# A change to a kernel

A Trainium2 kernel in raw Bass. Each change is traced through the code before it is run; then its result is given, and at the end why.

## The inputs

From the reference program:

~~~python
kernel_name = 'mk_gnn_resnorm_d4_gnn_r8_a44f54'
~~~

The reference program's inputs, by name, type and shape:

~~~text
x: float32 [6250, 128]
src: int32 [206250]
dst: int32 [206250]
edge_attr_64: float32 [206250, 64]
L0_gnn_W1: float32 [320, 128]
L0_gnn_b1: float32 [128]
L0_gnn_W2: float32 [128, 128]
L0_gnn_b2: float32 [128]
L0_gnn_U1: float32 [256, 128]
L0_gnn_c1: float32 [128]
L0_gnn_U2: float32 [128, 128]
L0_gnn_c2: float32 [128]
L0_gnn_gamma: float32 [128]
L0_gnn_beta: float32 [128]
L1_gnn_W: float32 [128, 128]
L1_gnn_att_src: float32 [4, 32]
L1_gnn_att_dst: float32 [4, 32]
L1_gnn_gat_bias: float32 [128]
L1_gnn_skip_W: float32 [128, 128]
L1_gnn_skip_b: float32 [128]
L1_gnn_ln_g: float32 [128]
L1_gnn_ln_b: float32 [128]
L2_gnn_W_src: float32 [128, 128]
L2_gnn_b_src: float32 [128]
L2_gnn_W_dst: float32 [128, 128]
L2_gnn_b_dst: float32 [128]
L2_gnn_W_val: float32 [128, 128]
L2_gnn_b_val: float32 [128]
L2_gnn_attn_l: float32 [4, 32]
L2_gnn_attn_r: float32 [4, 32]
L3_gnn_W: float32 [128, 128]
L3_gnn_att_src: float32 [8, 16]
L3_gnn_att_dst: float32 [8, 16]
L3_gnn_bias: float32 [128]
L3_gnn_gamma: float32 [128]
L3_gnn_beta: float32 [128]
~~~

## The kernel

This version passes the check below. Parts that the changes do not touch are left out, as marked.

~~~python
import concourse.bass as bass
from concourse import mybir
from contextlib import ExitStack
def gnn_program(nc, A, out):
    fp32 = mybir.dt.float32
    i32 = mybir.dt.int32
    ALU = mybir.AluOpType
    ACT = mybir.ActivationFunctionType
    AX = mybir.AxisListType
    P = 128
    N = out.shape[0]
    ED = A["edge_attr_64"].shape[0]
    K = A["src"].shape[2]
    CH = A["src"].shape[0]
    TILES = K * CH
    PAIRS = CH // 2
    GR = -(-K // 2)
    NP = A["x_cols"].shape[1]
    Q = 4
    BLK = Q * P
    NS = NP // BLK
    H, F = 8, 16
    FW = F + 1
    MW = H * FW
    SW = MW + H
    RW = SW + H
    JH = H * K
# ... lines 28 to 31 left out
    BATCH = [(0, 4), (4, 8), (8, 12), (12, K)]
    HALF = 8
# ... lines 34 to 41 left out
    with ctx:
        def sb(name, shape, dt=fp32):
            return ctx.enter_context(nc.sbuf_tensor(name, shape, dt))
# ... lines 45 to 54 left out
        rows = [dram("rows0", (NP, P))] + [dram(f"rows{l}", (NBLK * P, SW)) for l in (1, 2, 3)]
# ... lines 56 to 58 left out
        joins_all = dram("joins_all", (CH, JOIN))
        rel_all = dram("rel_all", (CH, K * P))
        acc = sb("acc", [P, NB + 2, SW])
        xT = sb("xT", [P, NP])
        G = sb("G", [P, 2, K, SW])
        msg = sb("msg", [P, 2, K, SW])
# ... lines 65 to 67 left out
        jtab = sb("jtab", [1, CH * GR], i32)
# ... lines 69 to 79 left out
        adz = part(GR * (JH + K - 1)).rearrange("p (g c) -> p g c", g=GR)
# ... lines 81 to 106 left out
        own_rows = part(3 * Q * MW).rearrange("p (r q n) -> p r q n", r=3, q=Q)
# ... lines 108 to 112 left out
        def ring(flat, at, count, width=BLK):
            return flat[:, at:at + count * width].rearrange("p (r n) -> p r n", r=count)
        lent = slice(NP - K * P, NP)
        spread = [[membT, second if l else xT[:, lent].rearrange("p (k n) -> p k n", k=K)] for l in range(4)]
# ... lines 117 to 121 left out
        assert 2 * Q * RW + 3 * BLK <= 2 * K * SW and 5 * BLK <= 2 * K * P and 3 * BLK <= K * P
# ... lines 123 to 135 left out
        iota = sb("iota", [P, P])
        number = sb("partition_numbers", [P, 1])
# ... lines 138 to 159 left out
        t_int = acc_flat[0:CH, 0:TE].bitcast(i32)
        t_flt = acc_flat[0:CH, TE:2 * TE]
        t_marks = acc_flat[0:CH, 2 * TE:2 * TE + 3 * K * P].rearrange("p (m n) -> p m n", m=3)
# ... lines 163 to 165 left out
        t_join = acc_flat[0:CH, TJ:TJ + JOIN]
        t_small = acc_flat[0:CH, TJ + JOIN:TJ + JOIN + 8 * S1].rearrange("p (m k) -> p m k", m=8)
# ... lines 168 to 173 left out
        b1rep = scratch[:, SO + 7 * P:SO + 8 * P]
        t_bias = scratch[0:1, SO + 8 * P:SO + 8 * P + 3 * RW].rearrange("p (l n) -> p l n", l=3)
        assert SO + 8 * P + 3 * RW <= 2 * K * SW
        assert TW + P <= (NB + 2) * SW
        ps = ctx.enter_context(nc.psum_tensor("ps", [P, 8, BLK], fp32))
        ps_sum = [ps[:, 2 + g // 3, (g % 3) * SW:(g % 3 + 1) * SW] for g in range(GR)]
        ps_pre = [ps[:, 0, :], ps[:, 1, :], ps[:, 5, :], ps[:, 6, :]]
        ps_sc = [ps[:, b, 0:P] for b in range(2)]
        ps_fac = ps[:, 6, 3 * P:3 * P + 2 * H]
        ps_run = ps[0:1, 6, 0:2 * H * S1]
        ps_col = ps[:, 6, 2 * P:2 * P + 2]
        ps_wgt = ps[:, 7, 0:JH]
        ps_max = ps[:, 7, P:P + JH]
        ps_iota = ps[:, 7, 3 * P:4 * P]
        ps_number = ps[:, 7, 2 * P:2 * P + 1]
        n_aggT, n_hidden, n_update, n_turned = (ps[:, k, :] for k in range(4))
        n_tab = [ps[:, 4 + k, 0:2 * RW] for k in range(2)]
        n_some = ps[0:NBLK, 4, 0:P]
        n_weighed, n_y_rows, f_relu_rows = ps[:, 0:2, :], ps[:, 6:8, :], ps[:, 4:6, :]
        loaded = sem("inputs_loaded")
        first_loaded = sem("first_inputs_loaded")
        x_loaded = [sem(f"features_loaded{k}") for k in range(4)]
        row0_stored = [sem(f"first_rows_stored{k}") for k in range(4)]
        gather_paced = sem("gather_paced")
        built = sem("constants_built")
        cleared = sem("weights_cleared")
        targets_in = sem("targets_loaded")
        step = sem("vector_setup_step")
# ... lines 202 to 207 left out
        iota_kept = sem("counts_kept")
# ... lines 209 to 213 left out
        memb_ready = chunk_sem("membership_ready")
# ... lines 215 to 218 left out
        messages = chunk_sem("messages_ready")
        summed = [chunk_sem(f"window_sums_of_part{p}_ready") for p in range(3)]
        added = [chunk_sem(f"window_sums_added{g}") for g in range(GR)]
# ... lines 222 to 236 left out
        fac_out, fac_spread, fac_used = (chunk_sem(f"factor_{w}") for w in ("turned", "spread", "applied"))
        max_first, max_ready, softened = chunk_sem("maxima_with_carry"), chunk_sem("maxima_ready"), chunk_sem("scores_softened")
        diff_ready, wgt_ready, wgt_turned = chunk_sem("differences_ready"), chunk_sem("weights_ready"), chunk_sem("weights_turned")
        maxf_ready, maxf_turned, maxf_kept = (chunk_sem(f"first_maxima_{w}") for w in ("ready", "turned", "kept"))
# ... lines 241 to 259 left out
        CHUNK_ROWS = [slice(0, CH // 16 * 16), slice(CH // 16 * 16, CH)]
# ... lines 261 to 282 left out
        def past(l, c):
            return 2 + CH * l + c
        def gpast(l, c):
            return 2 + CH * (l - 1) + c
        @block.sync
        def _(sp):
# ... lines 289 to 294 left out
            for k in range(4):
                d = slice(XP[k] * BLK, XP[k + 1] * BLK)
                load(xT[:, d], A["x_cols"][:, d], x_loaded[k])
                if k == 0:
                    load(b1rep, A["L0_gnn_b1"].rearrange("(o n) -> o n", o=1).to_broadcast([P, P]), first_loaded)
# ... lines 300 to 309 left out
            for counter in counters:
                sp.sem_inc(counter, 1)
# ... lines 312 to 330 left out
            for k, name in enumerate(REP):
                load(reps[:, k, :], A[name].rearrange("(o n) -> o n", o=1).to_broadcast([P, P]))
            load(t_skip, A["L1_gnn_skip_b"].rearrange("(o n) -> o n", o=1).to_broadcast([P, P]))
            sp.wait_ge(cleared, 1)
            for k, name in enumerate(("L1_gnn_W", "L2_gnn_W_val", "L3_gnn_W")):
                load(wext[:, k, 0:MW].rearrange("p (h f) -> p h f", h=H)[:, :, 0:F],
                     A[name].rearrange("p (h f) -> p h f", h=H))
            load(t_bias[:, 1, 0:MW].rearrange("p (h f) -> p h f", h=H)[:, :, 0:F],
# ... lines 339 to 349 left out
            def spread_targets(l, c, b):
                sp.dma_start(spread[l][b].rearrange("p k n -> p (k n)"),
                             rel_all[bass.ds(c, 1), :].to_broadcast([P, K * P])).then_inc(spread_in[b], 16)
            def load_marks(l, c, b):
                sp.dma_start(marks[0:JH, b, :], marks_all[bass.ds(c * K, K), :].unsqueeze(0)
                             .to_broadcast([H, K, 3 * P])).then_inc(marks_loaded[b], 16)
                sp.dma_start(join[0:1, b, :], joins_all[bass.ds(c, 1), :]).then_inc(marks_loaded[b], 16)
            def edges(l, c, b, h, last=False):
                if last:
                    return
                if l == 0:
                    sp.wait_ge(pre_ready[3], past(0, c))
                    spread_targets(l, c + 2, b)
                    load_edge_features(c + 2, b)
                sp.wait_ge(gathered[l // 2][b], 16 * K * (PAIRS * (l % 2) + h + 1))
                load_indices(l, c + 2, b)
                if l:
                    sp.wait_ge(dst_done, gpast(l, c))
                    spread_targets(l, c + 2, b)
                    sp.wait_ge(max_ready, gpast(l, c))
                    sp.wait_ge(maxf_ready, gpast(l, c))
                    sp.wait_ge(carry_ready, gpast(l, c))
                    load_marks(l, c + 2, b)
            def load_rows(l, s):
# ... lines 374 to 384 left out
                if l == 1:
                    sp.dma_start(own_rows[:, r, 0:n, :],
                                 rows[1][d, 0:MW].rearrange("(q p) c -> p q c", p=P)).then_inc(own_in[r], 16)
# ... lines 388 to 393 left out
            def store_table(l, s):
# ... lines 395 to 397 left out
                sp.dma_start(rows[l + 1][s * BLK:s * BLK + n * P, :].rearrange("(q p) c -> p q c", p=P),
                             tab[:, r, 0:n, 0:SW]).then_inc(stored[r], 16)
            def node_stage(l):
                sp.wait_ge(summed[2], past(l, CH - 1))
# ... lines 402 to 429 left out
            for l in range(4):
# ... lines 431 to 437 left out
                edges(l, 0, 0, 0)
                with sp.Fori(0, PAIRS - 2) as i:
                    edges(l, 2 * i + 1, 1, i)
                    edges(l, 2 * i + 2, 0, i + 1)
                edges(l, CH - 3, 1, PAIRS - 2)
                if l == 0:
                    sp.wait_ge(pre_ready[3], past(0, CH - 1))
# ... lines 445 to 458 left out
        def _(pool):
            nc.gpsimd.memset(ones[:, :], 1.0).then_inc(built, 1)
            nc.gpsimd.iota(iota[:, :], [[1, P]], base=0, channel_multiplier=0,
                           allow_small_or_imprecise_dtypes=True).then_inc(built, 1)
            nc.gpsimd.iota(number[:, :], [[0, 1]], base=0, channel_multiplier=1,
# ... lines 464 to 467 left out
            nc.gpsimd.memset(t_bias[:, :, 0:MW].rearrange("p l (h f) -> p l h f", h=H)[:, :, :, F], 1.0).then_inc(built, 1)
            pool.wait_ge(built, 5)
            pool.sem_inc(cleared, 1)
# ... lines 471 to 479 left out
                                    base=0, pattern=[[-2 * F, H // 2], [0, 2]], channel_multiplier=1).then_inc(built, 1)
            pool.wait_ge(built, 9)
            nc.gpsimd.affine_select(out=head4[:, :].rearrange("p (a b) -> p a b", b=2), in_=head4[:, :]
                                    .rearrange("p (a b) -> p a b", b=2), compare_op=ALU.is_ge, fill=0.0,
                                    base=2 * F - 1, pattern=[[2 * F, H // 2], [0, 2]],
                                    channel_multiplier=-1).then_inc(built, 1)
            nc.gpsimd.memset(minus_half[:, :], -0.5).then_inc(built, 1)
            def edges(l, c, b, h, early=False):
                pool.wait_ge(idx_loaded[b], 16 * (PAIRS * l + h + 1))
# ... lines 489 to 494 stand in the diff
                        bass.IndirectOffsetOnAxis(idx[:, b, t:t + 1], 0)).then_inc(gathered[l // 2][b], 16)
            def base_rows(l, s):
                g = NS * l + s
                n, x = QN[s], g % 3
                pool.wait_ge(x_in[x], 16 * (ring_uses(g, 3) + 1))
                if s >= 2:
                    pool.wait_ge(n_var[0], g - 1)
                if l == 0:
                    nc.gpsimd.tensor_tensor(rowsof(s_base[:, g % 2, 0:n * P]), rowsof(s_x[:, x, 0:n * P]),
                                            reps[:, 2, :].unsqueeze(1).to_broadcast([P, n, P]), ALU.add).then_inc(n_base, 1)
                else:
                    pool.wait_ge(own_in[x], 16 * (len([k for k in range(NS, g) if k % 3 == x]) + 1))
                    pool.wait_ge(n_sel, 1 if s < PART else 2)
                    nc.gpsimd.tensor_tensor(
                        s_base[:, g % 2, 0:n * P].rearrange("p (q h f) -> p q h f", q=n, h=H),
                        own_rows[:, x, 0:n, :].rearrange("p q (h f) -> p q h f", h=H)[:, :, :, 0:F],
                        shares(0, s).unsqueeze(3).to_broadcast([P, n, H, F]), ALU.mult).then_inc(n_base, 1)
            def residual_rows(l, s):
# ... lines 513 to 518 left out
                nc.gpsimd.tensor_tensor(rowsof(s_xb[:, x, 0:n * P]), rowsof(s_x[:, x, 0:n * P]),
                                        reps[:, 4 + l, :].unsqueeze(1).to_broadcast([P, n, P]), ALU.add).then_inc(n_xb, 1)
# ... lines 521 to 542 left out
            for l in range(4):
                if l:
                    pool.wait_ge(summed[2], past(l - 1, CH - 1))
# ... lines 546 to 553 left out
                for b in range(2):
                    edges(l, b, b, 0, early=True)
                with pool.Fori(0, PAIRS - 1) as i:
                    for b in range(2):
                        edges(l, 2 * i + 2 + b, b, i + 1)
# ... lines 559 to 568 left out
        def _(pe):
            mm = nc.tensor.matmul
            pe.wait_ge(first_loaded, 16 * 3)
            for s in range(NS):
# ... lines 573 to 576 left out
                for q in range(Q):
                    n = s * BLK + q * P
                    last = mm(ps[:, s % 2, q * P:(q + 1) * P], xT[:, n:n + P], w1[:, 0, :], start=True, stop=True)
                last.then_inc(row0_out, 1)
            for j in range(NBLK + 1):
# ... lines 582 to 584 left out
                last = mm(ps[:, 6 + k % 2, (j % 4) * P:(j % 4 + 1) * P], xT[:, P * j:P * (j + 1)], w1[:, 1, :],
                          start=True, stop=True)
                if j % 4 == 3 or j == NBLK:
                    last.then_inc(btab_out, 1)
            def late_setup():
                pe.wait_ge(loaded, 16 * N_LOADS)
                pe.wait_ge(step, STEP_ATT)
                for k, w in enumerate((0, 0, 1, 2, 3, 3)):
                    mm(ps[:, 7, k * H:(k + 1) * H], wT[:, w, :], atts[:, k, :], start=True, stop=True)
                mm(ps[0:1, 7, 48:56], col("L2_gnn_b_src"), atts[:, 2, :], start=True, stop=True)
                mm(ps[0:1, 7, 56:64], col("L2_gnn_b_dst"), atts[:, 3, :], start=True, stop=True)
                mm(ps[0:1, 7, 64:192], col("L0_gnn_b2"), u1[:, 1, :], start=True, stop=True)
                mm(ps[:, 7, 192:320], w2t, u1[:, 1, :], start=True, stop=True).then_inc(setup_pe, 1)
                pe.wait_ge(setup_copied, 1)
# ... lines 599 to 608 stand in the diff
                              msg[:, b, k, 0:width], start=k % 2 == 0, stop=k % 2 == 1 or k == K - 1)
                    for p in range(3):
                        if k + 1 == PARTED[p][1]:
                            last.then_inc(summed[p], 1)
            def window_numbers(c):
                return nc.values_load_multi_w_load_instructions(
                    jtab[0:1, bass.ds(c * GR, GR)], engines=(pe.engine,), min_val=0, max_val=NB - 1,
                    skip_runtime_bounds_check_because="targets are node numbers")[1]
            def pre(c, b, j, win):
                pe.wait_ge(pre_added[j], past(0, c - 1))
                for k in range(*BATCH[j]):
                    o = ps_pre[j][:, (k - BATCH[j][0]) * P:(k - BATCH[j][0] + 1) * P]
                    mm(o, spread[0][b][:, k, :], btab[:, bass.ds(win[k // 2], 1), :].rearrange("p o f -> p (o f)"),
                       start=True, stop=False)
                    h = k // HALF
                    last = mm(o, ef[:, b, (k - h * HALF) * P:(k - h * HALF + 1) * P], w1e[:, h, :], start=False, stop=True)
                last.then_inc(pre_ready[j], 1)
            def preactivations(c, b, h):
                win = window_numbers(c)
                pe.wait_ge(ef_loaded[b], 32 * (h + 1))
                pe.wait_ge(spread_ready, past(0, c))
                for j in range(4):
                    pre(c, b, j, win)
# ... lines 632 to 638 stand in the diff
                    pe.wait_ge(spread_ready, past(l, c))
                    pe.wait_ge(sc_copied, gpast(l, c - 2))
                for k in range(k0, k1):
                    last = mm(ps_sc[b][0:JH, :], adz[:, k // 2, K - 1 - k:K - 1 - k + JH], spread[l][b][:, k, :],
# ... lines 643 to 657 stand in the diff
                    last = mm(ps_col[0:JH, w:w + 1], carry[0:1, w * JH:(w + 1) * JH], ones[0:1, 0:1],
                              start=True, stop=True)
                last.then_inc(carry_out, 1)
                if l == 1:
                    pe.wait_ge(maxf_ready, gpast(l, c))
# ... lines 663 to 682 stand in the diff
                    pe.wait_ge(n_aggT_in, s)
                for q in range(QN[s]):
                    last = nc.tensor.transpose(n_aggT[:, q * P:(q + 1) * P], acc[:, 2 * (Q * s + q) + 1, 0:P], ident[:, :])
                last.then_inc(n_aggT_out, 1)
            def hidden_products(s):
                d = cols_of(s)
                n = QN[s] * P
                if d.stop > lent.start:
                    pe.wait_ge(features_back, 16)
                if s:
# ... lines 693 to 699 left out
            def update(l, s):
# ... lines 701 to 705 left out
                for q in range(QN[s]):
                    f = slice(q * P, (q + 1) * P)
                    if l == 0:
                        last = mm(n_update[:, f], s_hid[:, s % 2, f], u2[:, :], start=True, stop=True)
                    else:
                        mm(n_update[:, f], xT[:, s * BLK + q * P:s * BLK + (q + 1) * P], wsk[:, :],
                           start=True, stop=False)
                        last = mm(n_update[:, f], ones[0:1, :], reps[0:1, 3, :], start=False, stop=True)
                last.then_inc(n_upd, 1)
            def turn_rows(l, s):
# ... lines 716 to 719 left out
                for q in range(QN[s]):
                    f = slice(q * P, (q + 1) * P)
                    last = nc.tensor.transpose(n_turned[:, f], s_new[:, g % 3, f], ident[:, :])
                last.then_inc(n_newT, 1)
            def table_products(l, s):
# ... lines 725 to 728 left out
                for q in range(QN[s]):
                    n = s * BLK + q * P
                    last = mm(n_tab[q // 2][:, (q % 2) * RW:(q % 2 + 1) * RW], xT[:, n:n + P], wext[:, l, :],
                              start=True, stop=True)
                last.then_inc(n_tab_out, 1)
# ... lines 734 to 752 left out
                        turn_rows(l, s)
            for l in range(4):
                if l:
                    pe.wait_ge(added[GR - 1], past(l - 1, CH - 1))
                    node_stage(l - 1)
                    pe.wait_ge(n_tab_in, NS * l)
                else:
                    pe.wait_ge(btab_ready, NBLK // 4 + 1)
                    late_setup()
                if l:
# ... lines 763 to 773 stand in the diff
                    pe.wait_ge(b_in, s)
                for q in range(QN[s]):
                    last = nc.tensor.transpose(n_turned[:, q * P:(q + 1) * P], s_t[:, s % 2, q * P:(q + 1) * P],
                                               ident[:, :])
                last.then_inc(n_newT, 1)
            for s in range(NS):
                pe.wait_ge(f_res, s + 1)
                if s >= 2:
                    pe.wait_ge(n_xnew, OUTER + s - 1)
                for q in range(QN[s]):
                    last = nc.tensor.transpose(ps[:, s % 2, q * P:(q + 1) * P], s_t[:, s % 2, q * P:(q + 1) * P],
                                               ident[:, :])
                last.then_inc(n_newT, 1)
        @block.scalar
        def _(act):
# ... lines 789 to 794 left out
            for k in range(NBLK // 4 + 1):
# ... lines 796 to 798 left out
                src = ps[:, 6 + k % 2, :].rearrange("p (j f) -> p j f", j=4)
# ... lines 800 to 803 left out
            def window_numbers(c):
                return nc.values_load_multi_w_load_instructions(
                    jtab[0:1, bass.ds(c * GR, GR)], engines=(act.engine,), min_val=0, max_val=NB - 1,
                    skip_runtime_bounds_check_because="targets are node numbers")[1]
            def pad_scores(l, c):
                win = window_numbers(c)
                act.wait_ge(dst_done, gpast(l, c - 1))
                for g in range(GR):
                    last = copy(adz[:, g, K - 1:K - 1 + JH].rearrange("p (h k) -> p h k", k=K)[:, :, 0],
                                adt[:, bass.ds(win[g] + 1, 1), :].rearrange("p o h -> p (o h)"))
                last.then_inc(adz_ready, 1)
            def relu(c, b, j):
                act.wait_ge(pre_added[j], past(0, c))
# ... lines 817 to 821 left out
            def attention(l, c, b, h, ahead=True):
                act.wait_ge(gathered[l // 2][b], 16 * K * (PAIRS * (l % 2) + h + 1))
                copy(sflat[:, :].rearrange("p (h k) -> p h k", h=H),
                     G[:, b, :, MW:SW].rearrange("p k h -> p h k")).then_inc(sc_kept, 1)
                if ahead:
                    pad_scores(l, c + 1)
                act.wait_ge(seg_fwd, gpast(l, c))
                copy(pair_sm[0:JH, 0:P], ps_sc[b][0:JH, :]).then_inc(sc_copied, 1)
                act.wait_ge(fac_diff, gpast(l, c))
                nc.scalar.activation(factor[0:1, 2 * H:3 * H], factor[0:1, 2 * H:3 * H], ACT.Exp).then_inc(fac_exp, 1)
                if l == 1:
                    act.wait_ge(maxf_turned, gpast(l, c))
                    copy(msg[:, b, :, MW:SW].rearrange("p k h -> p h k"),
                         ps_max.rearrange("p (h k) -> p h k", h=H)).then_inc(maxf_kept, 1)
                act.wait_ge(diff_ready, gpast(l, c))
                nc.scalar.activation(wgt[0:JH, :], diff[0:JH, :], ACT.Exp).then_inc(wgt_ready, 1)
            def edges(l, c, b, h, ahead=True):
                if l == 0:
                    mlp(c, b)
                else:
                    attention(l, c, b, h, ahead)
            def normalise(dst, src, k, r, n, signal):
                for q in range(n):
                    f = slice(q * P, (q + 1) * P)
                    last = nc.scalar.activation(dst[:, f], src[:, f], ACT.Identity, bias=shift[:, k, r, q:q + 1],
                                                scale=rstd[:, k, r, q:q + 1])
                last.then_inc(signal, 1)
# ... lines 849 to 879 left out
            def keep_scores(l, s):
# ... lines 881 to 883 left out
                ad = tab[:, g % 2, 0:n, SW:RW]
                if l == 0:
                    copy(own_src[:, s * Q:s * Q + n, :], tab[:, g % 2, 0:n, MW:SW])
# ... lines 887 to 921 left out
            for l in range(4):
                if l:
                    act.wait_ge(added[GR - 1], past(l - 1, CH - 1))
# ... lines 925 to 929 left out
                edges(l, 0, 0, 0)
                with act.Fori(0, PAIRS - 1) as i:
                    edges(l, 2 * i + 1, 1, i)
                    edges(l, 2 * i + 2, 0, i + 1)
                edges(l, CH - 1, 1, PAIRS - 1, ahead=False)
# ... lines 935 to 946 left out
            def last_rows(s):
# ... lines 948 to 951 left out
                normalise(s_new[:, g % 3, :], ps[:, s % 2, :], 0, s % 2, QN[s], n_xnew)
# ... lines 953 to 960 left out
        def _(dve):
# ... lines 962 to 971 left out
            def first_rows(s):
                dve.wait_ge(row0_out, s + 1)
                if s >= 4:
                    dve.wait_ge(row0_stored[s % 4], 16 * (s // 4))
                tt(rowsof(scratch[:, (s % 4) * BLK:(s % 4 + 1) * BLK]), rowsof(ps[:, s % 2, :]),
                   b1rep.unsqueeze(1).to_broadcast([P, Q, P]), ALU.add).then_inc(row0_ready, 1)
            dve.wait_ge(first_loaded, 16 * 3)
            for s in range(NS):
                first_rows(s)
            dve.wait_ge(targets_in, 16 * 3)
            link(ts(jtab[0:1, :].rearrange("p (c g) -> p c g", c=CH),
# ... lines 983 to 997 stand in the diff
                                               (head4, "L2_gnn_attn_r"), (head8, "L3_gnn_att_src"), (head8, "L3_gnn_att_dst"))):
                    o = ts(atts[:, k, :], m[:, :], col(name), None, ALU.mult)
                link(tt(reps[:, 3, :], reps[:, 3, :], t_skip, ALU.add))
            def tables():
                link(nc.vector.tensor_copy(t_flt, t_int))
                by_tile = t_flt[:, 1:TE].rearrange("p (k n) -> p k n", k=K)
                m3 = t_marks[:, :, :]
                tt(m3[:, 0, 1:K * P], t_flt[:, 2:TE], t_flt[:, 1:TE - 1], ALU.not_equal)
                tt(m3[:, 1, :].rearrange("p (k n) -> p k n", k=K), by_tile, by_tile[:, :, 0:1].to_broadcast([CH, K, P]),
                   ALU.not_equal)
                tt(m3[:, 2, :].rearrange("p (k n) -> p k n", k=K), by_tile, by_tile[:, :, P - 1:P].to_broadcast([CH, K, P]),
# ... lines 1009 to 1011 left out
                first, last = by_tile[:, :, 0], by_tile[:, :, P - 1]
# ... lines 1013 to 1017 left out
                tt(single, first, last, ALU.is_equal)
                link(tt(cont[:, 1:K], first[:, 1:K], last[:, 0:K - 1], ALU.is_equal))
# ... lines 1020 to 1027 left out
                for k, (dst, src) in enumerate(((fwd[:, :, 1:S1], both), (bwd[:, :, 0:K], back), (c_in, cont), (c_back, nxt))):
                    o = ts(dst, src.unsqueeze(1).to_broadcast([CH, H, K]), 1.0, BIG, ALU.subtract, ALU.mult)
# ... lines 1030 to 1033 left out
            def extend_weights():
                dve.wait_ge(setup_pe, 1)
                nc.vector.tensor_copy(wext[:, :, MW:RW], ps[:, 7, 0:6 * H].rearrange("p (l n) -> p l n", l=3))
                nc.vector.tensor_copy(t_bias[:, 1, MW:RW], ps[0:1, 7, 48:64])
                nc.vector.tensor_copy(b2_u1[0:1, :], ps[0:1, 7, 64:192])
                nc.vector.tensor_copy(w2u[:, :], ps[:, 7, 192:320]).then_inc(setup_copied, 1)
                dve.wait_ge(setup_pe, 2)
                nc.vector.tensor_copy(biasrep[:, :, :].rearrange("p l n -> p (l n)"), ps[:, 7, 0:3 * RW]).then_inc(setup_copied, 1)
            def window_numbers(c):
                return nc.values_load_multi_w_load_instructions(
                    jtab[0:1, bass.ds(c * GR, GR)], engines=(dve.engine,), min_val=0, max_val=NB - 1,
# ... lines 1045 to 1048 left out
            def rescale(l, c, win):
                dve.wait_ge(fac_spread, gpast(l, c))
                two = acc[:, bass.ds(win[0], 2), :]
                dve.wait_ge(added[GR - 1], past(l, c - 1))
                if l == 1:
                    tt(two[:, :, MW:SW], two[:, :, MW:SW], fspread[:, H:2 * H].unsqueeze(1).to_broadcast([P, 2, H]), ALU.mult)
                a = two[:, :, 0:MW].rearrange("p w (h c) -> p w h c", h=H)
                tt(a, a, fspread[:, 0:H].unsqueeze(1).unsqueeze(3).to_broadcast([P, 2, H, FW]), ALU.mult).then_inc(fac_used, 1)
            def add_sums(l, c, win, g0, g1):
                width = (P + 1, SW, MW, MW)[l]
                for g in range(g0, g1):
                    if g == 0 and l:
                        dve.wait_ge(fac_used, gpast(l, c))
                    else:
                        dve.wait_ge(added[g - 1], past(l, c) if g else past(l, c - 1))
                    a = acc[:, bass.ds(win[g] + 1, 1), 0:width].rearrange("p o n -> p (o n)")
                    tt(a, a, ps_sum[g][:, 0:width], ALU.add).then_inc(added[g], 1)
            def mlp(c, b, h, prev=True, ahead=True):
                if ahead:
                    spread_membership(0, 1 - b, h + b)
                if prev:
                    win = window_numbers(c - 1)
                dve.wait_ge(gathered[0][b], 16 * K * (h + 1))
                for j in range(4):
                    k0, k1 = BATCH[j]
                    dve.wait_ge(pre_ready[j], past(0, c))
                    o = tt(msg[:, b, k0:k1, 0:P], G[:, b, k0:k1, 0:P],
                           ps_pre[j][:, 0:(k1 - k0) * P].rearrange("p (k f) -> p k f", k=k1 - k0),
                           ALU.add)
                    o.then_inc(pre_added[j], 1)
                dve.wait_ge(pre_added[3], past(0, c))
                dve.sem_inc(messages, 1)
                if prev:
                    dve.wait_ge(summed[2], past(0, c - 1))
                    add_sums(0, c - 1, win, 0, GR)
                if ahead:
                    make_membership(0, c + 1, 1 - b)
            def hk(a):
                return a.rearrange("p (h k) -> p h k", h=H)
            def spread_membership(l, b, h):
                dve.wait_ge(spread_in[b], 16 * (PAIRS * l + h + 1))
                tt(spread[l][b][:, :, :], spread[l][b][:, :, :], ps_number.unsqueeze(2).to_broadcast([P, K, P]),
                   ALU.is_equal).then_inc(spread_ready, 1)
            def attention(l, c, b, h, prev=True, ahead=True):
                if prev:
# ... lines 1094 to 1105 stand in the diff
                dve.wait_ge(sc_ready, gpast(l, c))
                scan(sm, brk, ps_sc[b][0:JH, :], -BIG, ALU.add, ALU.max).then_inc(seg_fwd, 1)
# ... lines 1108 to 1116 stand in the diff
                dve.wait_ge(seg_all, gpast(l, c))
                scan(fwd, join[0:1, b, 0:HS], ps_run[:, 0:HS], -BIG, ALU.add, ALU.max).then_inc(run_fwd, 1)
                scan(bwd[:, ::-1], join[0:1, b, HS:2 * HS][:, ::-1], ps_run[:, HS:2 * HS][:, ::-1], -BIG,
                     ALU.add, ALU.max).then_inc(run_back, 1)
                dve.wait_ge(run_fwd, gpast(l, c))
                dve.wait_ge(run_back, gpast(l, c))
                nc.vector.tensor_copy(hk(ps_run[:, 0:HS])[:, :, 0], hk(fwd)[:, :, K]).then_inc(run_kept, 1)
                both = runs[0:1, 0:2 * (HS + 1)].rearrange("p (w n) -> p w n", w=2)[:, :, 0:HS]
                both = both.rearrange("p w (h k) -> p w h k", h=H)[:, :, :, 0:K]
                tt(carry[0:1, :].rearrange("p (w h k) -> p w h k", w=2, h=H), both,
                   join[0:1, b, 2 * HS:JOIN].rearrange("p (w h k) -> p w h k", w=2, h=H), ALU.add).then_inc(carry_ready, 1)
                dve.wait_ge(carry_ready, gpast(l, c))
                if prev:
                    dve.wait_ge(fac_spread, gpast(l, c - 1))
                c0 = hk(carry[0:1, 0:JH])[:, :, 0]
                nc.vector.tensor_copy(factor[0:1, 0:H], c0).then_inc(fac_max, 1)
                tt(factor[0:1, H:2 * H], c0, hk(bwd)[:, :, 0], ALU.max).then_inc(fac_raw, 1)
                dve.wait_ge(fac_max, gpast(l, c))
                dve.wait_ge(fac_raw, gpast(l, c))
                f2 = factor[0:1, 0:2 * H]
# ... lines 1137 to 1142 stand in the diff
                dve.wait_ge(max_first, gpast(l, c))
                stt(top, nl, ps_col[0:JH, 1:2], top, ALU.add, ALU.max).then_inc(max_ready, 1)
                dve.wait_ge(max_ready, gpast(l, c))
                if l == 1:
                    stt(maxf[0:JH, :], brk, -1.0 / BIG, top, ALU.mult, ALU.mult).then_inc(maxf_ready, 1)
                    dve.wait_ge(maxf_ready, gpast(l, c))
                else:
                    dve.sem_inc(maxf_ready, 1)
                dve.wait_ge(sc_copied, gpast(l, c))
                both = pair_sm[0:JH, :]
                stt(both, both, SLOPE, both, ALU.mult, ALU.max).then_inc(softened, 1)
                dve.wait_ge(softened, gpast(l, c))
# ... lines 1155 to 1168 stand in the diff
                else:
                    attention(l, c, b, h, prev, ahead)
            def finish_edges(l):
                win = window_numbers(CH - 1)
                if l:
                    keep_factor(l, CH - 1)
                    rescale(l, CH - 1, win)
                dve.wait_ge(summed[0], past(l, CH - 1))
                add_sums(l, CH - 1, win, 0, 3)
                dve.wait_ge(summed[2], past(l, CH - 1))
                add_sums(l, CH - 1, win, 3, GR)
                dve.wait_ge(added[GR - 1], past(l, CH - 1))
# ... lines 1181 to 1199 left out
            def all_sums(dst, a, j0, j1, step=1):
                def cols_at(p0, p1, i):
                    v = acc[p0:p1, 2 * j0 + i:2 * j1 + i - 1:2, :]
                    return v[:, :, a] if step == 1 else v[:, :, 0:MW].rearrange("p j (h f) -> p j h f", h=H)[:, :, :, a]
# ... lines 1204 to 1212 left out
            def counts_of_all():
                nc.vector.memset(adt[0:64, 2 * NBLK:2 * NBLK + 1, :], 0.0)
                number, inverse, some = (counts[:, m, :] for m in range(3))
                all_sums(number, P, 0, NBLK)
                then(ts(inverse, number, 1.0, None, ALU.max))
                then(nc.vector.reciprocal(inverse, inverse))
                tt(some, number, inverse, ALU.mult).then_inc(n_counts, 1)
            def own_scores(part):
# ... lines 1221 to 1226 left out
                all_sums(by_head(e1), slice(MW, SW), j0, j1)
# ... lines 1228 to 1232 left out
                tt(sel[:, :, d], em[:, 0:2, d], em[:, 2:3, d].to_broadcast([P, 2, n]), ALU.subtract).then_inc(n_dm, 1)
            def own_shares(part):
# ... lines 1235 to 1242 left out
                o = tt(sel[:, :, d], sel[:, :, d], zsum[:, d].unsqueeze(1).to_broadcast([P, 2, n]), ALU.mult)
# ... lines 1244 to 1254 left out
            def weighed(e, w, dst=None):
                n = w.shape[1]
                f = of_heads(e)
                return tt(f if dst is None else dst, f, w.unsqueeze(3).to_broadcast([P, n, H, F]), ALU.mult)
# ... lines 1259 to 1262 left out
            def means(s):
                e = both_halves(s, 0, P)
                inv = counts[:, 1, s * Q:s * Q + QN[s]].unsqueeze(2).to_broadcast([P, QN[s], P])
                tt(e, e, inv, ALU.mult).then_inc(n_agg, 1)
            def shared_sums(s):
                g = NS + s
                weighed(both_halves(s, 0, MW), shares(1, s), wide(n_weighed[:, g % 2, 0:QN[s] * P], QN[s])).then_inc(n_agg, 1)
# ... lines 1270 to 1282 left out
            def residual(l, s):
# ... lines 1284 to 1288 left out
                if l < 2:
                    dve.wait_ge(n_y, g + 1)
                    then(tt(rowsof(y), rowsof(y), reps[:, l, :].unsqueeze(1).to_broadcast([P, n, P]), ALU.mult))
# ... lines 1292 to 1300 left out
            def value_sums(s):
                g = NS * 2 + s
                weighed(both_halves(s, 0, MW), weights_of(s), wide(n_weighed[:, g % 2, 0:QN[s] * P], QN[s])).then_inc(n_agg, 1)
            def table(l, s):
# ... lines 1305 to 1310 left out
                for h in range(-(-n // 2)):
                    m = min(2, n - 2 * h)
                    o = tt(tab[:, r, 2 * h:2 * h + m, :], n_tab[h][:, 0:m * RW].rearrange("p (q n) -> p q n", q=m),
                           biasrep[:, l, :].unsqueeze(1).to_broadcast([P, m, RW]), ALU.add)
# ... lines 1315 to 1361 left out
            for l in range(4):
# ... lines 1363 to 1368 left out
                if l == 0:
                    tables()
                    dve.wait_ge(loaded, 16 * N_LOADS)
                    late_setup()
                    assert done[0] == STEP_ATT, done
                    extend_weights()
                    for k in range(4):
                        dve.wait_ge(row0_stored[k], 16 * len(range(k, NS, 4)))
                    link(nc.vector.memset(msg[:, :, :, P:P + 1], 1.0))
                    dve.wait_ge(built, N_BUILT)
                    dve.wait_ge(btab_ready, NBLK // 4 + 1)
                else:
                    dve.wait_ge(n_adt, NS * l)
                nc.vector.tensor_copy(ps_iota, iota[:, :]).then_inc(iota_kept, 1)
                nc.vector.tensor_copy(ps_number, number[:, 0:1]).then_inc(iota_kept, 1)
                dve.wait_ge(iota_kept, 2 * (l + 1))
                spread_membership(l, 0, 0)
                if l == 0:
                    make_membership(0, 0, 0)
                    edges(l, 0, 0, 0, prev=False)
                    dve.wait_ge(tables_in, 16 * 8)
                nc.vector.memset(acc[:, :, :], 0.0).then_inc(acc_clear, 1)
                dve.wait_ge(acc_clear, l + 1)
                if l:
                    edges(l, 0, 0, 0, prev=False)
                with dve.Fori(0, PAIRS - 1) as i:
                    edges(l, 2 * i + 1, 1, i)
                    edges(l, 2 * i + 2, 0, i + 1)
                edges(l, CH - 1, 1, PAIRS - 1, ahead=False)
                finish_edges(l)
            inverse_weights(1e-16, 1e-30, 0)
            for t in SLOTS:
# ... lines 1401 to 1403 left out
                if s is not None:
                    if s >= 2:
                        dve.wait_ge(n_newT, OUTER + s - 1)
                    weighed(both_halves(s, 0, MW), weights_of(s),
# ... lines 1408 to 1419 left out
            for t in SLOTS:
                s = at(t, 0)
                if s is not None:
                    dve.wait_ge(n_newT, OUTER + NS + s + 1)
                    moments(ps[:, s % 2, :], 0, s % 2, QN[s], n_var[0])
# ... lines 1425 to 1438 left out
def kernel(**inputs):
# ... lines 1440 to 1442 left out
    P, K = 128, 13
    a = {k: np.ascontiguousarray(v) for k, v in inputs.items()}
    n = a["x"].shape[0]
    edges = a["src"].shape[0]
    chunks = -(-edges // (P * K))
    pad = chunks * P * K - edges
# ... lines 1449 to 1465 left out
    before = np.concatenate([np.full((1, 1), -1, rows.dtype), rows[:-1, -1:]])
# ... lines 1467 to 1477 left out
~~~

## The check

Each version is built for the chip and then run in the instruction-level simulator with its race detector on. The run must end, and the outputs must be finite and agree with the reference within bounds. A version can fail by a data race, a semaphore race, a deadlock, NaN or inf, wrong values, a read of memory that it has not written, or a refusal by the build. The simulator fills memory that was never written with NaN and refuses most reads of bytes that still belong to an earlier tile. The race detector takes semaphore waits and drains, with what follows from them, as order. Queue order serves between TensorE's matmuls and transposes, except in the row-tile case below; on another engine it does not order a compute instruction's write after an earlier compute instruction's read, whatever the distance. It also counts as data races, when nothing orders them, two engines on one PSUM bank and 32-partition quadrant, reads included; two matmuls from different row tiles of one tiling mode into one bank and quadrant; and two Pool instructions in which different Q7 cores both read or both write the same 16 partitions, the cores being counted from each operand's start partition. A wait on an engine's compute instruction covers its earlier compute instructions. Most reads of SBUF or PSUM bytes last written under another tensor's name are refused, padding included.

## Change 1, to the kernel above

~~~diff
--- before.py
+++ after.py
@@ -489,6 +489,12 @@
                 if not early:
                     pool.wait_ge(messages, past(l, c - 2))
                 pool.sem_inc(gather_paced, 1)
+                if not early:
+                    if l == 0:
+                        pool.wait_ge(summed[0], past(l, c - 2))
+                    else:
+                        pool.wait_ge(summed[2], past(l, c - 3))
+                    pool.sem_inc(gather_paced, 1)
                 for t in range(K):
                     nc.gpsimd.indirect_dma_start(
                         G[:, b, t, 0:rows[l].shape[1]], None, rows[l],
@@ -599,10 +605,16 @@
                 mm(ps[:, 7, 0:3 * RW], ones[0:1, :], t_bias.rearrange("p l n -> p (l n)"),
                    start=True, stop=True).then_inc(setup_pe, 1)
                 pe.wait_ge(setup_copied, 2)
-            def sums(l, c, b, width, parts):
-                pe.wait_ge(memb_ready, past(l, c))
-                pe.wait_ge(added[GR - 1], past(l, c - 1))
-                for k in range(K):
+            def sums(l, c, b, k0=0, k1=K):
+                width = (P + 1, SW, MW, MW)[l]
+                if k0 == 0:
+                    pe.wait_ge(memb_ready, past(l, c))
+                    pe.wait_ge(added[GR - 1], past(l, c - 1))
+                    if l:
+                        pe.wait_ge(messages, past(l, c))
+                    if l == 1:
+                        pe.wait_ge(maxf_kept, gpast(l, c))
+                for k in range(k0, k1):
                     if l == 0 and k in (0, 4, 8, 12):
                         pe.wait_ge(hidden[k // 4], past(0, c))
                     last = mm(ps_sum[k // 2][:, 0:width], memb[:, b, k * P:(k + 1) * P],
@@ -632,7 +644,7 @@
             def mlp(c, b, h, ahead=True):
                 if ahead:
                     preactivations(c + 1, 1 - b, h + b)
-                sums(0, c, b, P + 1, None)
+                sums(0, c, b)
             def target_scores(l, c, b, k0, k1):
                 if k0 == 0:
                     pe.wait_ge(adz_ready, gpast(l, c))
@@ -643,15 +655,19 @@
                               start=k == 0, stop=False)
                 if k1 == K:
                     last.then_inc(dst_done, 1)
-            def attention(l, c, b, ahead=True):
+            def attention(l, c, b, prev=True, ahead=True):
                 pe.wait_ge(sc_kept, gpast(l, c))
                 mm(ps_sc[b][0:JH, :], sflat[:, :], ident[:, :], start=False, stop=True).then_inc(sc_ready, 1)
+                if prev:
+                    sums(l, c - 1, 1 - b, 0, 4)
                 pe.wait_ge(seg_all, gpast(l, c))
                 for w, e, s in ((0, P - 1, 1), (1, 0, 0)):
                     last = mm(ps_run[:, w * H * S1:(w + 1) * H * S1].rearrange("p (h k) -> p h k", h=H)[:, :, s:s + K],
                               segm[0:JH, e:e + 1], ident[0:JH, 0:JH].rearrange("p (h k) -> p h k", h=H),
                               start=True, stop=True)
                 last.then_inc(ends_out, 1)
+                if prev:
+                    sums(l, c - 1, 1 - b, 4, 6)
                 pe.wait_ge(run_kept, gpast(l, c))
                 pe.wait_ge(carry_ready, gpast(l, c))
                 for w in range(2):
@@ -663,20 +679,18 @@
                     nc.tensor.transpose(ps_max, maxf[0:JH, :], ident[0:JH, 0:JH]).then_inc(maxf_turned, 1)
                 pe.wait_ge(wgt_ready, gpast(l, c))
                 nc.tensor.transpose(ps_wgt, wgt[0:JH, :], ident[0:JH, 0:JH]).then_inc(wgt_turned, 1)
-                if ahead:
-                    target_scores(l, c + 1, 1 - b, 0, K)
                 pe.wait_ge(memb_ready, past(l, c))
                 pe.wait_ge(fac_less, gpast(l, c))
                 mm(ps_fac, memb[0:1, b, 0:P], factor[0:1, 2 * H:4 * H], start=True, stop=True).then_inc(fac_out, 1)
-                pe.wait_ge(messages, past(l, c))
-                if l == 1:
-                    pe.wait_ge(maxf_kept, gpast(l, c))
-                sums(l, c, b, SW if l == 1 else MW, None)
-            def edges(l, c, b, h, ahead=True):
+                if prev:
+                    sums(l, c - 1, 1 - b, 6, K)
+                if ahead:
+                    target_scores(l, c + 1, 1 - b, 0, K)
+            def edges(l, c, b, h, prev=True, ahead=True):
                 if l == 0:
                     mlp(c, b, h, ahead)
                 else:
-                    attention(l, c, b, ahead)
+                    attention(l, c, b, prev, ahead)
             def turn_means(s):
                 pe.wait_ge(n_agg, s + 1)
                 if s:
@@ -763,11 +777,13 @@
                     target_scores(l, 0, 0, 0, K)
                 else:
                     preactivations(0, 0, 0)
-                edges(l, 0, 0, 0)
+                edges(l, 0, 0, 0, prev=False)
                 with pe.Fori(0, PAIRS - 1) as i:
                     edges(l, 2 * i + 1, 1, i)
                     edges(l, 2 * i + 2, 0, i + 1)
                 edges(l, CH - 1, 1, PAIRS - 1, ahead=False)
+                if l:
+                    sums(l, CH - 1, 1)
             for s in range(NS):
                 pe.wait_ge(b_feat, s + 1)
                 if s:
@@ -983,15 +999,16 @@
                     t_dst[0:1, :].rearrange("p (c k) -> p c k", c=CH)[:, :, 0:K:2], 6, None, ALU.arith_shift_right))
             link(ts(t_dst, t_dst, P - 1, None, ALU.bitwise_and))
             link(nc.vector.tensor_copy(rel[:, :], t_dst))
-            def make_membership(l, c, b):
-                for p in range(3):
+            def make_membership(l, c, b, parts=(0, 1, 2)):
+                for p in parts:
                     k0, k1 = PARTED[p]
                     n = k1 - k0
                     r = rel[:, bass.ds(c * K + k0, n)].unsqueeze(2).to_broadcast([P, n, P])
                     w = ps_iota.unsqueeze(1).to_broadcast([P, n, P])
                     dve.wait_ge(summed[p], past(l, c - 2))
                     last = tt(memb[:, b, k0 * P:k1 * P].rearrange("p (k n) -> p k n", k=n), r, w, ALU.is_equal)
-                last.then_inc(memb_ready, 1)
+                if 2 in parts:
+                    last.then_inc(memb_ready, 1)
             def late_setup():
                 dve.wait_ge(built, N_BUILT)
                 for k, (m, name) in enumerate(((head4, "L1_gnn_att_src"), (head4, "L1_gnn_att_dst"), (head4, "L2_gnn_attn_l"),
@@ -1094,12 +1111,8 @@
                     win = window_numbers(c - 1)
                 if ahead:
                     spread_membership(l, 1 - b, h + b)
-                make_membership(l, c, b)
                 if prev:
                     keep_factor(l, c - 1)
-                    rescale(l, c - 1, win)
-                    dve.wait_ge(summed[0], past(l, c - 1))
-                    add_sums(l, c - 1, win, 0, 3)
                 brk, nf, nl = (marks[0:JH, b, m * P:(m + 1) * P] for m in range(3))
                 sm = segm[0:JH, :]
                 dve.wait_ge(marks_loaded[b], 32 * (PAIRS * (l - 1) + h + 1))
@@ -1108,9 +1121,7 @@
                 dve.wait_ge(seg_fwd, gpast(l, c))
                 body = segm[0:JH, 0:P - 1][:, ::-1]
                 scan(body, marks[0:JH, b, 1:P][:, ::-1], body, segm[0:JH, P - 1:P], ALU.add, ALU.max).then_inc(seg_all, 1)
-                if prev:
-                    dve.wait_ge(summed[1], past(l, c - 1))
-                    add_sums(l, c - 1, win, 3, 4)
+                make_membership(l, c, b, (0,))
                 HS = H * S1
                 fwd, bwd = runs[0:1, 0:HS], runs[0:1, HS:2 * HS]
                 dve.wait_ge(ends_out, gpast(l, c))
@@ -1137,6 +1148,7 @@
                 stt(f2, f2, SLOPE, f2, ALU.mult, ALU.max).then_inc(fac_soft, 1)
                 dve.wait_ge(fac_soft, gpast(l, c))
                 tt(factor[0:1, 2 * H:3 * H], factor[0:1, 0:H], factor[0:1, H:2 * H], ALU.subtract).then_inc(fac_diff, 1)
+                make_membership(l, c, b, (1,))
                 top = pair_sm[0:JH, P:2 * P]
                 dve.wait_ge(carry_out, gpast(l, c))
                 stt(top, nf, ps_col[0:JH, 0:1], sm, ALU.add, ALU.max).then_inc(max_first, 1)
@@ -1155,14 +1167,16 @@
                 tt(diff[0:JH, :], pair_sm[0:JH, 0:P], top, ALU.subtract).then_inc(diff_ready, 1)
                 dve.wait_ge(fac_exp, gpast(l, c))
                 ts(factor[0:1, 2 * H:3 * H], factor[0:1, 2 * H:3 * H], 1.0, None, ALU.subtract).then_inc(fac_less, 1)
-                if prev:
-                    dve.wait_ge(summed[2], past(l, c - 1))
-                    add_sums(l, c - 1, win, 4, GR)
+                make_membership(l, c, b, (2,))
                 dve.wait_ge(wgt_turned, gpast(l, c))
                 tt(msg[:, b, :, 0:MW].rearrange("p k (h f) -> p k h f", h=H),
                    G[:, b, :, 0:MW].rearrange("p k (h f) -> p k h f", h=H),
                    ps_wgt.rearrange("p (h k) -> p k h", h=H).unsqueeze(3).to_broadcast([P, K, H, FW]),
                    ALU.mult).then_inc(messages, 1)
+                if prev:
+                    rescale(l, c - 1, win)
+                    dve.wait_ge(summed[2], past(l, c - 1))
+                    add_sums(l, c - 1, win, 0, GR)
             def edges(l, c, b, h, prev=True, ahead=True):
                 if l == 0:
                     mlp(c, b, h, prev, ahead)
~~~

### Trace

1. Hunks, in the diff's order.
- Pool `edges`: new waits on `summed[0]` (l = 0) or `summed[2]` (l > 0) and a second `gather_paced` increment ahead of the gathers into `G`.
- PE `sums`: gets `k0, k1`; waits on `memb_ready`, `added[GR - 1]`, `messages`, `maxf_kept` move inside `k0 == 0`; banks 2 to 4 (`ps_sum`), `memb`, `msg`.
- PE `mlp`: call signature only.
- PE `attention`: sums of chunk c - 1 run in three pieces (k 0–3, 4–5, 6–12); `target_scores` goes last; banks 0, 1, 6, 7.
- PE layer loop: `prev=False` on chunk 0, trailing `sums(l, CH - 1, 1)`.
- DVE `make_membership`: gets `parts`; `memb_ready` rises with part 2; reads `ps_iota` (bank 7).
- DVE `attention`, four hunks: the membership parts are spread through the chunk; `rescale` and all `add_sums` of c - 1 move after the `messages` write.

2. Numbers. K = 13, GR = 7, MW = 136, SW = 144, JH = 104. `ps_sum[g]` lies in bank 2 for g 0–2 (k 0–5), bank 3 for g 3–5 (k 6–11), bank 4 for g 6 (k 12). `past(l, c - 2)` = CH·l + c, so chunk counters start at 1 and `past(l, c)` is the value after chunk c. The values of `PARTED` are left out. The old pairing of `summed[0]` with g 0–2 puts `PARTED[0][1]` at 6 or more.

3. Pool waits: a cycle? For l > 0, pool at chunk c waits for `summed[2]` of c - 3, raised inside PE `attention(c - 2)`. That needs gathers of c - 2 at most, issued earlier. For l = 0, `summed[0]` of c - 2 comes from `mlp(c - 2)`, after `preactivations(c - 1)`, which waits on `pre_added` of c - 2 and loads that SP issues after `pre_ready[3]` of c - 3. None needs gather c. First trip c = 2, l = 1: `past(1, -1)` = CH + 1, reached at the end of layer 0. No printed line waits on `gather_paced`. No cycle.

4. PE/DVE cycle in attention, chunk c = 5. PE `sums(4, 0, 4)` waits for `memb_ready` (4), `messages` (4) and `added[6]` of chunk 3; the last comes at the tail of DVE `attention(4)`, after `summed[2]` (3), raised in PE `attention(4)`. DVE `make_membership(5, (0,))` waits for `summed[0]` (3), also from PE `attention(4)`. DVE part 2 precedes `memb_ready` (5), which PE needs before `ps_fac`; it needs only `summed[2]` (3). DVE `rescale(4)` needs `fac_spread` (4), raised by `keep_factor(l, c - 1)` at the head. `summed[2]` (4) comes after `fac_out` (5), which needs `fac_less` (5), issued earlier by DVE. Last chunk: the trailing `sums(l, CH - 1, 1)` needs `added[6]` of CH - 2, from the tail of DVE's last `attention`; `finish_edges` then gets its `summed` values. Each wait is met.

5. `ps_sum` banks. PE's first write for chunk c - 1 follows `pe.wait_ge(added[GR - 1], past(l, c - 1))` taken with c - 1, which covers all reads of chunk c - 2. DVE reads all seven groups after `dve.wait_ge(summed[2], past(l, c - 1))`. The cuts at k = 4 and 6 are even, so no `start`/`stop` pair is split. In `finish_edges`, `add_sums(0, 3)` reads bank 2 after `summed[0]` while PE writes banks 3 and 4. Closed by those waits.

6. `msg` slot b. DVE writes it for chunk c; PE read it for c - 2. `make_membership(l, c, b, (2,))` waits `summed[2]` at `past(l, c - 2)` just before the write. For l = 1, ACT writes `msg[:, b, :, MW:SW]` after `maxf_turned` (c), a PE instruction later than the sums of c - 2, and the wait covers earlier PE work. `memb` slot b: each part waits `summed[p]` of c - 2. PE's `ps_fac` read of `memb[0:1, b, 0:P]` for c - 2 precedes sums k = 6 to 12 of c - 3 and so precedes `summed[0]` of c - 2. Safe.

7. `fspread` and `acc`. `keep_factor` is left out. `rescale(c - 1)` reads `fspread` at the tail of `attention(c)`; `add_sums` g = 0 then waits `fac_used`, so the read is complete before the next `keep_factor`. The sequence on `acc` remains rescale(c - 1), add(c - 1), rescale(c), with `added[GR - 1]` waited in `rescale`. The values keep their order.

8. Bank 7. It holds `ps_wgt` (columns 0–103), `ps_max` (128–231), `ps_number` (256) and `ps_iota` (384–511). DVE reads `ps_iota` on all 128 partitions. PE writes `ps_max` and `ps_wgt` by transposes of `[104, 128]` operands, also on 128 partitions. The Trainium skill, PSUM — Partial Sum Buffer, states that two engines on one bank and quadrant collide even at disjoint columns. Before the change, the membership stood at the head of `attention`, and later waits on DVE instructions covered it.

9. Parts 0 and 1. Both are issued before `maxf_ready` and `diff_ready` of chunk c. The `ps_max` transpose waits `maxf_ready`, raised by the `stt` for l = 1; the `ps_wgt` transpose follows `wgt_ready`, which follows `diff_ready`. These waits cover earlier DVE instructions. Against chunk c - 1, DVE waited `wgt_turned` (c - 1). For ACT's read of `ps_max` (c - 1): part 0 follows `ends_out` (c), which PE raises after `sums(c - 1, 0, 4)` waited `maxf_kept`. Ordered.

10. Part 2: is its read of `ps_iota` ordered against the `ps_wgt` transpose of the same chunk? DVE order: `tt(diff...)` with `diff_ready`, wait `fac_exp`, `ts(...)` with `fac_less`, `make_membership(l, c, b, (2,))`, and only then `dve.wait_ge(wgt_turned, ...)`. PE order: `pe.wait_ge(wgt_ready, gpast(l, c))`, transpose into `ps_wgt`, and only then `pe.wait_ge(memb_ready, past(l, c))`. `wgt_ready` comes from ACT's Exp after `diff_ready`, which is earlier than part 2, so PE knows nothing of part 2. DVE's waits before part 2 are `fac_exp` (ACT, before its `diff_ready` wait) and `summed[2]` of c - 2 (earlier PE work), so DVE knows nothing of the transpose. Neither side waits for the other: PE writes and DVE reads bank 7 unordered, first at l = 1, c = 0.

11. The same part meets more at l = 1. The `ps_max` transpose follows `maxf_ready`, issued before part 2; no DVE wait before part 2 (`sc_copied`, `softened`, `fac_exp`) follows it. ACT's copy out of `ps_max` after `maxf_turned` is likewise unordered with part 2, since no DVE wait before part 2 follows it. These are two further conflicts on bank 7.

12. Remaining places. `target_scores` into `ps_sc[1 - b]` now runs later and keeps its `sc_copied` wait; its `spread_ready` and `adz_ready` come from the heads of the DVE and ACT chunks. Layer 0 keeps all three parts together. No new memory or operand form appears.

13. Weighing. No deadlock, semaphore fault or value change was found in steps 3 to 7. The missing order of steps 10 and 11 follows from the wait structure and holds on every schedule. Forecast: the race detector reports a bank 7 conflict between part 2's `ps_iota` read and the PE transposes, or ACT's read, in the first chunk of layer 1.

Verdict before the run: it fails with a data race (chance of passing: 4 in 100).

### Result

The version failed with a data race.

~~~text
PsumBankConflict: PSUM bank conflict (core 0): DVE READ(ps) and the earlier PE WRITE(ps) both use PSUM bank 7, partitions 0-31, and nothing orders them: the earlier instruction is PE instruction #5204 and engine DVE is only synchronized with PE instructions through #5203.
Prior Instruction I-3019 :  PE Matmult wait:S[first_maxima_ready]>=2 out=[dt.float32@ps_set+3712:[[4096, 128], [1, 104]]] in=[dt.float32@ident_set:[[128, 104], [1, 104]], dt.float32@shared_set+4470:[[14592, 104], [1, 128]]] start_tensor_calc=True stop_tensor_calc=True is_transpose=True tile_size=(128, 128) tile_position=(0, 0)  update:S[first_maxima_turned]++1
Current Instruction I-7564 : DVE TensorTensor wait:S[window_sums_of_part2_ready]>=124 out=[dt.float32@memb_set+1408:[[3328, 128], [1, 256]]] in=[dt.float32@rel_set+11:[[1612, 128], [1, 2], [0, 128]], dt.float32@ps_set+3968:[[4096, 128], [0, 2], [1, 128]]] op=AluOpType.is_equal  update:S[membership_ready]++1
~~~

## Trying a fix

Step 11 found this fault: PE #5204, which waits `first_maxima_ready` >= 2, is the `ps_max` transpose of chunk 0 in layer 1. The DVE read at `ps_set+3968` is `ps_iota` in part 2, whose `window_sums_of_part2_ready` >= 124 counts older sums. The ordering wait, `wgt_turned`, stands one line too late.

~~~diff
--- before.py
+++ after.py
@@ -1168,6 +1168,6 @@
                 dve.wait_ge(fac_exp, gpast(l, c))
                 ts(factor[0:1, 2 * H:3 * H], factor[0:1, 2 * H:3 * H], 1.0, None, ALU.subtract).then_inc(fac_less, 1)
+                dve.wait_ge(wgt_turned, gpast(l, c))
                 make_membership(l, c, b, (2,))
-                dve.wait_ge(wgt_turned, gpast(l, c))
                 tt(msg[:, b, :, 0:MW].rearrange("p k (h f) -> p k h f", h=H),
                    G[:, b, :, 0:MW].rearrange("p k (h f) -> p k h f", h=H),
~~~

`wgt_turned` covers both PE transposes and, through `wgt_ready`, ACT's `ps_max` copy. The next transposes wait for later DVE instructions, so part 2 is ordered on both sides. PE asks for `memb_ready` only after raising `wgt_turned`, so no cycle forms. Part 2 still precedes the `msg` write and keeps its `summed[2]` wait. Counts and values are unchanged. The remaining risk is a hidden fault in left-out code such as `keep_factor` or the node stage; a pass is likely. Chance of passing: 87 in 100.

The patched version passed the check.

The run confirms the order given by `wgt_turned` and shows no second fault in the simulator; the patched version was not run on a chip. The patch cures the fault: part 2 is now ordered after both transposes and ACT's copy. It gives up the overlap of part 2 with the work that leads to `wgt_turned`, and PE's `ps_fac` product now waits for a later part 2. The other spread of the membership stays.

## Why change 1 failed

The rule is in the message and in the Trainium skill, PSUM — Partial Sum Buffer: two engines must be ordered per bank and quadrant, even at disjoint columns. In the kernel before the change, the whole membership stood at the head of `attention`, so PE's wait on `maxf_ready` covered it.

On a chip, an overlap in time would by that page raise `PSUM_COLLISION` and could corrupt `memb` (not run).

The trace in hindsight. Step 11 named the reported pair; step 10 set out the same missing order for `ps_wgt`, which PE issues later, and placed it at l = 1, c = 0, the chunk that the message gives for `ps_max`. Step 9 is false in one reason: part 0 is issued before `dve.wait_ge(ends_out, gpast(l, c))`, not after it. Its conclusion holds by another chain: ACT's `ps_max` copy of c - 1 precedes the Exp that raises `wgt_ready`, PE waits for that before the transpose that raises `wgt_turned`, and DVE waited `wgt_turned` of c - 1. Step 2 inferred a bound on the left-out `PARTED`; the message gives part 2 as k 11 to 12 (1408/128 = 11, two tiles), and step 5's `finish_edges` check still rests on that inference. Steps 4 and 7 rested on the left-out `keep_factor`. The patched version keeps the new waits and the order of the sums, and moves only part 2 behind `wgt_turned`. Its pass settles for the simulator the doubts on cycles and values in steps 3 to 7.

To carry over. When an instruction that reads a constant kept in PSUM moves later in its engine's stream, list every other engine's access to that bank and quadrant and check that the moved read still lies before a signal they wait on or after a wait on them; disjoint columns do not separate them.
